# A change to a kernel

A Trainium2 kernel in raw Bass. Each change is traced through the code before it is run; then its result is given, and at the end why.

## The inputs

From the reference program:

~~~python
kernel_name = 'mk_gnn_ffn_d4_gnn_r16_22e692'
~~~

The reference program's inputs, by name, type and shape:

~~~text
x: float32 [3125, 256]
src: int32 [50000]
dst: int32 [50000]
edge_attr_256: float32 [50000, 256]
L0_gnn_W: float32 [256, 8, 32]
L0_gnn_att_src: float32 [8, 32]
L0_gnn_att_dst: float32 [8, 32]
L0_gnn_bias: float32 [256]
L0_ffn_gate_w: float32 [256, 16]
L0_ffn_gate_b: float32 [16]
L0_ffn_w1: float32 [16, 256, 512]
L0_ffn_b1: float32 [16, 512]
L0_ffn_w2: float32 [16, 512, 256]
L0_ffn_b2: float32 [16, 256]
L0_ffn_gamma: float32 [256]
L0_ffn_beta: float32 [256]
L1_gnn_W: float32 [8, 256, 32]
L1_gnn_a_src: float32 [8, 32]
L1_gnn_a_dst: float32 [8, 32]
L1_ffn_Wr: float32 [256, 8]
L1_ffn_br: float32 [8]
L1_ffn_W1: float32 [8, 256, 512]
L1_ffn_b1: float32 [8, 512]
L1_ffn_W2: float32 [8, 512, 256]
L1_ffn_b2: float32 [8, 256]
L1_ffn_gamma: float32 [256]
L1_ffn_beta: float32 [256]
L2_gnn_W1: float32 [256, 8, 32]
L2_gnn_a_src1: float32 [8, 32]
L2_gnn_a_dst1: float32 [8, 32]
L2_gnn_b1: float32 [256]
L2_gnn_W2: float32 [256, 1, 256]
L2_gnn_a_src2: float32 [1, 256]
L2_gnn_a_dst2: float32 [1, 256]
L2_gnn_b2: float32 [256]
L2_ffn_W_gat: float32 [256, 16]
L2_ffn_att_src: float32 [4, 4]
L2_ffn_att_dst: float32 [4, 4]
L2_ffn_b_gat: float32 [16]
L2_ffn_ln_gamma: float32 [16]
L2_ffn_ln_beta: float32 [16]
L2_ffn_W1: float32 [4, 256, 512]
L2_ffn_b1: float32 [4, 512]
L2_ffn_W2: float32 [4, 512, 256]
L2_ffn_b2: float32 [4, 256]
L2_ffn_edge_index: int32 [2, 65536]
L3_gnn_Wq: float32 [256, 256]
L3_gnn_bq: float32 [256]
L3_gnn_Wk: float32 [256, 256]
L3_gnn_bk: float32 [256]
L3_gnn_Wv: float32 [256, 256]
L3_gnn_bv: float32 [256]
L3_gnn_We: float32 [256, 256]
L3_gnn_Ws: float32 [256, 256]
L3_gnn_bs: float32 [256]
L3_ffn_Wr: float32 [256, 8]
L3_ffn_br: float32 [8]
L3_ffn_W1: float32 [8, 256, 256]
L3_ffn_b1: float32 [8, 256]
L3_ffn_g1: float32 [8, 256]
L3_ffn_be1: float32 [8, 256]
L3_ffn_m1: float32 [8, 256]
L3_ffn_v1: float32 [8, 256]
L3_ffn_W2: float32 [8, 256, 256]
L3_ffn_b2: float32 [8, 256]
L3_ffn_g2: float32 [8, 256]
L3_ffn_be2: float32 [8, 256]
L3_ffn_m2: float32 [8, 256]
L3_ffn_v2: float32 [8, 256]
L3_ffn_Wo: float32 [8, 256, 256]
L3_ffn_bo: float32 [8, 256]
~~~

## The kernel

This version passes the check below. Parts that the changes do not touch are left out, as marked.

~~~python
import math
from contextlib import ExitStack
import numpy as np
import concourse.bass as bass
from concourse import mybir
F32 = mybir.dt.float32
BF16 = mybir.dt.bfloat16
I32 = mybir.dt.int32
U32 = mybir.dt.uint32
ALU = mybir.AluOpType
ACT = mybir.ActivationFunctionType
AX = mybir.AxisListType
P = 128
N_NODES = 3125
D = 256
DC = D // P
NT = -(-N_NODES // P)
NPAD = NT * P
LAST = N_NODES - (NT - 1) * P
N_EDGES = 50000
HEADS = 8
C = D // HEADS
ROW = D + HEADS
STEPS = (N_EDGES + NT * (P - 1)) // P + 1
BATCH = 8
SLOTS = 4
KK = P // HEADS
# ... lines 28 to 33 stand in the diff
NEG = -1.0e30
UN = 5
assert NT % UN == 0
CK = 16
# ... lines 38 to 41 left out
PIECES = 3
MOE_T = (2 * NPAD + MOE_E * (P - 1)) // P
HC = C + 1
HW = HEADS * HC
RW = HW + HEADS
assert STEPS % (2 * CK) == 0 and CK * HEADS == P and CK == 4 * GR
class Phase:
    def __init__(self, nc, name):
        self.nc, self.name, self.stack = nc, name, ExitStack()
# ... lines 51 to 55 left out
    def sb(self, name, shape, dt=F32):
        return self.stack.enter_context(self.nc.sbuf_tensor(f"{self.name}_{name}", shape, dt))
    def psum(self, name, shape, dt=F32):
        return self.stack.enter_context(self.nc.psum_tensor(f"{self.name}_{name}", shape, dt))
    def sem(self, name):
        return self.stack.enter_context(self.nc.semaphore(f"{self.name}_{name}"))
class Chain:
    def __init__(self, eng, sem):
        self.eng, self.sem, self.n = eng, sem, 0
# ... lines 65 to 110 left out
            def _(sp):
                full = (NT - 1) * P
                sp.dma_start(K.x[:, 0:NT - 1, :], x_in[0:full, :].rearrange("(t p) d -> p t d", p=P)).then_inc(x_in_sem, 16)
                sp.wait_ge(x_zero, 1)
                sp.dma_start(K.x[0:LAST, NT - 1, :], x_in[full:N_NODES, :]).then_inc(x_in_sem, 16)
                sp.wait_ge(x_in_sem, 32)
def edge_schedule(nc, K, src, dst, unused_rows):
    G4 = 4
    KP = STEPS // G4
    NCH, CH = 125, N_EDGES // 125
    SHIFTS = 7
    with Phase(nc, "sched") as ph:
        pad_d = [nc.dram_tensor(f"{s}_pad", (EPAD // P, P), I32, kind="Internal").ap() for s in ("src", "dst")]
# ... lines 124 to 159 left out
        rows = ph.sb("rows", [KP, G4, 2, P])
# ... lines 161 to 169 left out
        last = ph.sb("last", [KP, G4, P])
# ... lines 171 to 175 left out
        pads, ld, made, dv, offs, rdy = (ph.sem(s) for s in ("pads", "ld", "made", "dv", "offs", "rdy"))
# ... lines 177 to 180 left out
        with nc.Block() as block:
# ... lines 182 to 234 left out
            def _(act):
                act.wait_ge(zeros_set, 1)
                for n in range(16):
                    act.dma_start(unused_rows.rearrange("r d -> (r d)").rearrange("(n p q) -> n p q", n=16, p=P)[n], zeros[:]).then_inc(zeroed, 16)
                act.wait_ge(zeroed, 256)
# ... lines 240 to 336 left out
            def _(pe):
# ... lines 338 to 340 left out
                for n, frm in enumerate((rel, bad, None, idc, last)):
# ... lines 342 to 345 left out
                    for g in range(G4):
                        rows_of = rows[:, g, 0, :] if frm is None else frm[:, g, :]
                        turned = nc.tensor.transpose(ps_tab[:, g * KP:(g + 1) * KP], rows_of, K.ident[0:KP, 0:KP])
                    turned.then_inc(tab_done, 1)
def norm_stats(nc, dve, ch, y, ph, stats_done, var_ready, std_ready, eps, stat, mean, rstd, a, b):
    with dve.Fori(0, NT // UN) as i:
        for u in range(UN):
            nc.vector.bn_stats(stat[:, bass.ds(i * UN + u, 1), :].rearrange("p a s -> p (a s)"),
# ... lines 354 to 360 stand in the diff
    ch.link(nc.vector.scalar_tensor_tensor(rstd[:], b[:], 0.25, b[:], ALU.mult, ALU.mult))
# ... lines 362 to 368 stand in the diff
    ch.link(nc.vector.tensor_scalar(b[:], b[:], -0.5, 1.5, ALU.mult, ALU.add))
    ch.link(nc.vector.tensor_tensor(rstd[:], b[:], rstd[:], ALU.mult))
def norm_and_transpose(nc, K, name, y, xn, xnT, norm=True):
    with Phase(nc, name) as ph:
        stat = ph.sb("stat", [P, NT, 6])
        mean, rstd, a, b = (ph.sb(s, [P, NT]) for s in ("mean", "rstd", "a", "b"))
        ps = [ph.psum(f"ps{u}", [P, DC, P]) for u in range(UN)]
        stats_done, var_ready, std_ready, dv, xn_ready, turned, kept = (
            ph.sem(s) for s in ("stats_done", "var_ready", "std_ready", "dv", "xn_ready", "turned", "kept"))
        with nc.Block() as block:
# ... lines 379 to 391 left out
            def _(pe):
                for t in range(NT):
# ... lines 394 to 399 left out
                    last.then_inc(turned, 1)
            @block.scalar
            def _(act):
                if norm:
                    act.wait_ge(var_ready, 1)
                    nc.scalar.activation(b[:], a[:], ACT.Sqrt).then_inc(std_ready, 1)
                with act.Fori(0, NT // UN) as i:
# ... lines 407 to 412 stand in the diff
            return stack.enter_context(nc.sbuf_tensor(name, shape, dt))
        self.x = sb("x", [P, NT, D])
        self.ident = sb("ident", [P, P])
        self.ones = sb("ones", [P, P])
        self.col = sb("col", [P, P])
        self.row = sb("row", [P, 1])
# ... lines 419 to 433 left out
        self.of_tile = sb("of_tile", [P, CK])
        self.of_head = sb("of_head", [P, HEADS])
# ... lines 436 to 442 stand in the diff
        prod = ph.sb("prod", [P, 2, DC, D])
# ... lines 444 to 449 stand in the diff
        with nc.Block() as block:
            @block.gpsimd
            def _(pool):
                nc.gpsimd.memset(h[:, :, 0:HW].rearrange("p t (h c) -> p t h c", c=HC)[:, :, :, C], 1.0).then_inc(ones_set, 1)
            @block.sync
            def _(sp):
# ... lines 456 to 464 left out
                with sp.Fori(0, NT // UN) as i:
                    sp.wait_ge(h_kept, i * UN + UN)
                    sp.dma_start(h_rows[bass.ds(i * UN * P, UN * P), :].rearrange("(t p) d -> p t d", p=P),
                                 h[:, bass.ds(i * UN, UN), 0:RW]).then_inc(stored, 16)
                sp.wait_ge(stored, 16 * (NT // UN))
# ... lines 470 to 476 stand in the diff
                        ch.note(nc.vector.tensor_tensor(prod[:, a, c, :], w[:, c, 0:D], a_b[:, a, :], ALU.mult))
# ... lines 478 to 481 left out
                for a in range(2):
# ... lines 483 to 488 stand in the diff
                for j in range(PIECES):
                    piece = adp[:, 0:NT, j, :]
# ... lines 491 to 494 left out
                if own is not None:
                    ch.link(nc.vector.tensor_tensor(own[:], h[:, :, HW:RW], near, ALU.add))
# ... lines 497 to 504 stand in the diff
                        last = nc.tensor.matmul(ps[t % UN][:], xnT[:, c, t * P:(t + 1) * P], w[:, c, :], start=(c == 0), stop=(c == DC - 1))
# ... lines 506 to 517 stand in the diff
    MW = HW + (HEADS if loops else 0)
    NG4 = CK // GR
# ... lines 520 to 522 left out
    with Phase(nc, name) as ph:
# ... lines 524 to 529 left out
        lg = ph.sb("lg", [P, 2, CK, HEADS])
# ... lines 531 to 535 left out
        top = ph.sb("top", [HEADS, 2, 2 * CK])
# ... lines 537 to 570 left out
            def _(sp):
                for c in range(NCK):
                    if c >= 2:
                        sp.wait_ge(hotT_built, c - 1)
                    sp.dma_start(rel_b[:, c % 2, :], over_partitions(K.rel_rows[c * CK:(c + 1) * CK, :].rearrange("s e -> (s e)"))).then_inc(rel_in[c % 2], 16)
# ... lines 576 to 814 left out
    _, ids = nc.values_load_multi_w_load_instructions(K.blk_row[0:1, bass.ds(c * CK, CK)], engines=(engine,), min_val=0, max_val=NT,
                                                            skip_runtime_bounds_check_because="edge_schedule counts the blocks that a step is past: 0 to NT whatever the edges are")
    return ids
def segment_softmax(nc, K, name, L):
    with Phase(nc, name) as ph:
# ... lines 820 to 831 left out
        PAIR = 4
        ps = [ph.psum(f"ps{u}", [P, PAIR, P]) for u in range(2)]
# ... lines 834 to 836 left out
        turned, lt_kept, dv, col_ready, row_ready, carry_ready, init_ready, maxed, turned2, L_less, ex = (
            ph.sem(s) for s in ("turned", "lt_kept", "dv", "col_ready", "row_ready", "carry_ready", "init_ready", "maxed", "turned2", "L_less", "ex"))
        groups = [range(g, min(g + PAIR, RUN)) for g in range(0, RUN, PAIR)]
# ... lines 840 to 842 left out
            def _(sp):
                for kk in range(KK):
                    sp.dma_start(keys[kk * HEADS:(kk + 1) * HEADS, :],
                                 over_partitions(K.keys_d[0, kk * RUNE:kk * RUNE + RUNE + 2], HEADS)).then_inc(keyin, 16)
# ... lines 847 to 874 left out
            def _(pool):
                for q, gs in enumerate(groups):
                    nc.gpsimd.tensor_copy(ft[:, gs[0] * P:(gs[-1] + 1) * P].rearrange("p (g k h) -> p g k h", k=KK, h=HEADS),
                                          by_run[:, gs[0]:gs[-1] + 1]).then_inc(packed, 1)
            @block.scalar
            def _(act):
                for q, gs in enumerate(groups):
                    act.wait_ge(turned, q + 1)
                    nc.scalar.copy(lt[:, gs[0] * P:(gs[-1] + 1) * P].rearrange("p (g e) -> p g e", e=P), ps[q % 2][:, 0:len(gs), :]).then_inc(lt_kept, 1)
                act.wait_ge(L_less, len(groups))
                nc.scalar.activation(L[:], L[:], ACT.Exp)
# ... lines 886 to 928 left out
def aggregate_values(nc, K, name, L, accs, edge_rows):
    assert CK == 2 * BATCH
    with Phase(nc, name) as ph:
# ... lines 932 to 934 left out
        PSL = 8
        ps = [ph.psum(f"ps{m}", [P, ROW]) for m in range(PSL)]
# ... lines 937 to 940 left out
            def _(sp):
                for n in range(NB):
                    if n >= SLOTS:
                        sp.wait_ge(weighed, n - SLOTS + 1)
                    sp.dma_start(stage[:, n % SLOTS], edge_rows[n * BATCH:(n + 1) * BATCH].rearrange("s p d -> p s d")).then_inc(gathered[n % SLOTS], 16)
# ... lines 946 to 973 left out
            def _(pool):
                nc.gpsimd.memset(accs[1], 0.0).then_inc(zeroed, 1)
# ... lines 976 to 997 left out
    acc = accs[0]
    with Phase(nc, name) as ph:
        r = ph.sb("r", [P, NT, HEADS])
        dv = ph.sem("dv")
# ... lines 1002 to 1013 left out
def finish_gat(nc, K, name, acc, eps, bias, out, relu=False, add=True, own_rows=None, own=None):
    with Phase(nc, name) as ph:
# ... lines 1016 to 1020 left out
        dv, bias_in, own_in, biased, to_exp, exp_made = (ph.sem(s) for s in ("dv", "bias_in", "own_in", "biased", "to_exp", "exp_made"))
        with nc.Block() as block:
            if bias is not None:
                @block.sync
                def _(sp):
                    sp.dma_start(b[:], over_partitions(bias)).then_inc(bias_in, 16)
                    if own_rows is not None:
                        sp.dma_start(own_h[:], own_rows.rearrange("(t p) d -> p t d", p=P)[:, :, 0:HW]).then_inc(own_in, 16)
            if own_rows is not None:
                @block.scalar
                def _(act):
                    act.wait_ge(to_exp, 1)
                    nc.scalar.activation(share[:], share[:], ACT.Exp).then_inc(exp_made, 1)
            if bias is not None and add and not relu:
                @block.gpsimd
                def _(pool):
                    pool.wait_ge(bias_in, 16)
                    nc.gpsimd.tensor_tensor(out[:], out[:], b[:].unsqueeze(1).to_broadcast([P, NT, D]), ALU.add).then_inc(biased, 1)
            @block.vector
            def _(dve):
# ... lines 1041 to 1043 left out
                flat = res[:, :, 0:D]
# ... lines 1045 to 1077 left out
def gat_layer(nc, K, name, w_view, att, att_heads, eps, bias, src_x=None, dst_x=None, relu=False, add=True, norm=True, loops=False):
    h_rows = nc.dram_tensor(f"{name}_h_rows", (NPAD, RW), F32, kind="Internal").ap()
    src_x = K.x if src_x is None else src_x
    dst_x = K.x if dst_x is None else dst_x
    with Phase(nc, name + "_attn") as keep:
        adp = keep.sb("adp", [P, NT + 1, PIECES, HEADS], BF16)
        own = keep.sb("own", [P, NT, HEADS]) if loops else None
# ... lines 1085 to 1092 stand in the diff
GT = 5
GN = GT * P
# ... lines 1095 to 1104 stand in the diff
            @block.sync
            def _(sp):
                sp.dma_start(w[:], wr.rearrange("(c p) e -> p c e", p=P)).then_inc(w_in, 16)
# ... lines 1108 to 1120 stand in the diff
def top2_gates(nc, K, name, lg, E, gates):
    with Phase(nc, name) as ph:
# ... lines 1123 to 1128 left out
        dv, gap_ready, exp_ready = ph.sem("dv"), ph.sem("gap_ready"), ph.sem("exp_ready")
# ... lines 1130 to 1151 left out
            def _(act):
                act.wait_ge(gap_ready, 1)
                nc.scalar.activation(gap[:], gap[:], ACT.Exp).then_inc(exp_ready, 1)
# ... lines 1155 to 1157 left out
        dv, less, ex = ph.sem("dv"), ph.sem("less"), ph.sem("ex")
# ... lines 1159 to 1169 left out
            def _(act):
                act.wait_ge(less, 1)
                nc.scalar.activation(lg[:], lg[:], ACT.Exp).then_inc(ex, 1)
def global_gates(nc, K, name, xnT, wr, br, capacity, gates, picked_w, picked):
    E = 8
# ... lines 1175 to 1183 left out
        row = ph.sb("row", [1, E + 2])
        ps = ph.psum("ps", [P, 64])
        w_in, dv, feat_ready, made, to_exp, ex, row_ready, spread = (
            ph.sem(n) for n in ("w_in", "dv", "feat_ready", "made", "to_exp", "ex", "row_ready", "spread"))
        with nc.Block() as block:
            @block.sync
            def _(sp):
                sp.dma_start(w[:], wr.rearrange("(c p) e -> p c e", p=P)).then_inc(w_in, 16)
                sp.dma_start(b[:], br.rearrange("(a e) -> a e", a=1)).then_inc(w_in, 16)
# ... lines 1193 to 1238 left out
            def _(act):
                for n in range(3):
                    act.wait_ge(to_exp, n + 1)
                    part = r[1][:] if n < 2 else r[1][:, 0:1]
                    nc.scalar.activation(part, part, ACT.Exp).then_inc(ex, 1)
def gated_bias(nc, K, name, gates, E, b2, acc, residual):
    TG = 4
# ... lines 1246 to 1249 left out
        groups = [range(g, min(g + TG, NT)) for g in range(0, NT, TG)]
        pairs = [range(t, min(t + 2, NT)) for t in range(0, NT, 2)]
        assert len(groups) < len(bank) and TG * P == 2 * D
        b_in, turned, kept, made, added = (ph.sem(n) for n in ("b_in", "turned", "kept", "made", "added"))
        with nc.Block() as block:
            @block.sync
            def _(sp):
                sp.dma_start(b[:], b2).then_inc(b_in, 16)
# ... lines 1258 to 1272 left out
            def _(act):
                for g, ts in enumerate(groups):
                    act.wait_ge(turned, g + 1)
                    nc.scalar.copy(gT[:, ts[0]:ts[-1] + 1, :].rearrange("e t p -> e (t p)"), bank[g][0:E, 0:len(ts) * P]).then_inc(kept, 1)
# ... lines 1277 to 1286 left out
def experts(nc, K, name, xnT, acc, gates, E, w1, b1, w2, func, F, picked=None, af=None):
# ... lines 1288 to 1301 left out
        claimed, h_made, h_kept, y_done, added = (ph.sem(n) for n in ("claimed", "h_made", "h_kept", "y_done", "added"))
# ... lines 1303 to 1395 left out
    E = MOE_E
# ... lines 1397 to 1405 left out
        keep = ph.sb("keep", [P, E, NT])
        upto = ph.sb("upto", [P, E, NT])
        at = ph.sb("at", [P, NT, E])
# ... lines 1409 to 1419 left out
        last = ph.sb("last", [1, E])
        ps_within = ph.psum("ps_within", [P, NT, E])
        ps_total = ph.psum("ps_total", [P, NT, E])
        dv, gap_ready, exp_ready, both_made, counted = (ph.sem(s) for s in ("dv", "gap_ready", "exp_ready", "both_made", "counted"))
# ... lines 1424 to 1482 left out
            def _(act):
                act.wait_ge(gap_ready, 1)
                nc.scalar.activation(gap[:], gap[:], ACT.Exp).then_inc(exp_ready, 1)
            @block.tensor
            def _(pe):
                pe.wait_ge(both_made, 1)
                nc.tensor.matmul(ps_within[:].rearrange("p t e -> p (t e)"), later[:], both[:].rearrange("p t e -> p (t e)"), start=True, stop=True)
                nc.tensor.matmul(ps_total[:].rearrange("p t e -> p (t e)"), K.ones[:], both[:].rearrange("p t e -> p (t e)"), start=True, stop=True).then_inc(counted, 1)
def dispatch_pairs(nc, K, name, gates, b2, slot, acc, pair_rows):
    E = MOE_E
# ... lines 1493 to 1495 left out
        ps = [ph.psum(f"ps{m}", [P, D]) for m in range(4)]
        psg = [ph.psum(f"psg{m}", [E, P]) for m in range(4)]
        sent = [ph.sem(f"sent{g}") for g in range(NT // UN)]
        b_in, turned, kept, made, added = (ph.sem(n) for n in ("b_in", "turned", "kept", "made", "added"))
        with nc.Block() as block:
            @block.gpsimd
            def _(pool):
                for t in range(NT):
                    for a in range(2):
                        nc.gpsimd.indirect_dma_start(out=pair_rows, out_offset=bass.IndirectOffsetOnAxis(ap=slot[:, a, t:t + 1], axis=0),
                                                     in_=acc[:, t, :], in_offset=None).then_inc(sent[t // UN], 16)
                for g in range(NT // UN):
                    pool.wait_ge(sent[g], 32 * UN)
            @block.sync
            def _(sp):
                sp.dma_start(b[:], b2).then_inc(b_in, 16)
# ... lines 1512 to 1525 left out
            def _(act):
                for t in range(NT):
                    act.wait_ge(turned, t + 1)
                    nc.scalar.copy(gT[:, t, :], psg[t % 4][:]).then_inc(kept, 1)
            @block.vector
            def _(dve):
                for t in range(NT):
                    dve.wait_ge(sent[t // UN], 32 * UN)
                    dve.wait_ge(made, t + 1)
                    nc.vector.tensor_tensor(acc[:, t, :], acc[:, t, :], ps[t % 4][:], ALU.add).then_inc(added, 1)
def sorted_experts(nc, K, name, plan, pair_rows, out_rows, w1, b1, w2, func):
    E, F, R, NB = MOE_E, 512, MOE_R, 4
# ... lines 1538 to 1555 left out
        w_in, b_in, w_ready, x_turned, x_kept, h_made, h_kept, h_turned, hT_made, y_made, y_kept = (
            ph.sem(n) for n in ("w_in", "b_in", "w_ready", "x_turned", "x_kept", "h_made", "h_kept", "h_turned", "hT_made", "y_made", "y_kept"))
# ... lines 1558 to 1688 left out
            def _(sp):
                af.load(sp)
            @block.gpsimd
            def _(pool):
                for n in range(2 * NT):
                    t, a = n // 2, n % 2
                    if n >= NB:
                        pool.wait_ge(added, n - NB + 1)
                    nc.gpsimd.indirect_dma_start(out=y[:, n % NB, :], out_offset=None, in_=out_rows,
                                                 in_offset=bass.IndirectOffsetOnAxis(ap=slot[:, a, t:t + 1], axis=0)).then_inc(y_in[n % NB], 16)
# ... lines 1699 to 1713 left out
    def __init__(self, ph):
        self.expert = ph.sb("tile_expert", [1, MOE_T], I32)
        self.shelf = ph.sb("tile_shelf", [1, MOE_T], I32)
        self.need = ph.sb("tile_need", [1, MOE_T], I32)
        self.last = ph.sb("expert_last", [1, MOE_E], I32)
class Affine:
    def __init__(self, nc, ff, gamma, beta):
        self.nc, self.gamma, self.beta = nc, gamma, beta
        self.stat = ff.sb("stat", [P, NT, 6])
        self.gb = ff.sb("gb", [P, 2, D])
    def sems(self, ph):
        self.gb_in, self.stats_done = ph.sem("gb_in"), ph.sem("stats_done")
# ... lines 1726 to 1731 left out
    def stats(self, y, t):
        self.nc.vector.bn_stats(self.stat[:, t, :], y[:, t, :])
def norm_affine_add(nc, K, name, y, af):
    with Phase(nc, name) as ph:
        stat, gb = af.stat, af.gb
        mean, rstd, a, b = (ph.sb(s, [P, NT]) for s in ("mean", "rstd", "a", "b"))
        var_ready, std_ready, dv, scaled = (ph.sem(s) for s in ("var_ready", "std_ready", "dv", "scaled"))
        with nc.Block() as block:
            @block.vector
            def _(dve):
                ch = Chain(dve, dv)
                row_scales(nc, dve, ch, var_ready, std_ready, 1e-5, stat, mean, rstd, a, b)
                with dve.Fori(0, NT // UN) as i:
                    for u in range(UN):
                        t = bass.ds(i * UN + u, 1)
                        flat = y[:, t, :].rearrange("p a s -> p (a s)")
# ... lines 1748 to 1754 left out
            def _(act):
                act.wait_ge(var_ready, 1)
                nc.scalar.activation(b[:], a[:], ACT.Sqrt).then_inc(std_ready, 1)
# ... lines 1758 to 1761 left out
            def _(dve):
                nc.vector.tensor_tensor(K.x[:], K.x[:], y[:], ALU.add)
def edge_layer(nc, K, name, w, b, edge_attr):
    SCALE = 1.0 / math.sqrt(C)
    kv_rows = nc.dram_tensor(f"{name}_kv_rows", (NPAD, 2 * D), F32, kind="Internal").ap()
    val_rows = nc.dram_tensor(f"{name}_val_rows", (STEPS, P, D), F32, kind="Internal").ap()
    with Phase(nc, name + "_attn") as keep:
        L = keep.sb("L", [P, STEPS, HEADS])
        with Phase(nc, name + "_q") as qk:
# ... lines 1771 to 1791 stand in the diff
        with nc.Block() as block:
            @block.sync
            def _(sp):
# ... lines 1795 to 1797 left out
                for t in range(NT):
                    sp.wait_ge(kept, 2 * t + 2)
                    sp.dma_start(kv_rows[t * P:(t + 1) * P, :], kv[:, t % 2, :]).then_inc(stored[t % 2], 16)
                for m in range(2):
# ... lines 1802 to 1809 stand in the diff
                        for a, n in enumerate(pair):
# ... lines 1811 to 1819 stand in the diff
                    nc.vector.tensor_tensor(q[:, t, :], ps[2 * (t % 2)][:, 0, :], bs[:, 0, :], ALU.add).then_inc(added, 1)
                    nc.vector.tensor_tensor(K.x[:, t, :], K.x[:, t, :], ps[2 * (t % 2)][:, 1, :], ALU.add).then_inc(kept, 1)
# ... lines 1822 to 1824 left out
                    nc.vector.tensor_tensor(kv[:, t % 2, :].rearrange("p (a f) -> p a f", a=2), ps[2 * (t % 2) + 1][:], bs[:, 1:3, :], ALU.add).then_inc(kept, 1)
# ... lines 1826 to 1995 left out
def three_layer_experts(nc, K, name, xnT, acc, gates, E, w, vec):
# ... lines 1997 to 2001 left out
    with Phase(nc, name) as ph:
# ... lines 2003 to 2013 left out
        v_in, dv, var_ready, std_ready, vec_ready, claimed, h_made, h_kept, y_done, added, pair_set = (
            ph.sem(n) for n in ("v_in", "dv", "var_ready", "std_ready", "vec_ready", "claimed", "h_made", "h_kept", "y_done", "added", "pair_set"))
# ... lines 2016 to 2018 left out
        with nc.Block() as block:
# ... lines 2020 to 2105 left out
            def _(act):
# ... lines 2107 to 2109 left out
                def pair(j):
                    act.wait_ge(pair_set, j * 4 + 4)
                    for v in range(PER):
                        u = j * PER + v
                        act.wait_ge(y_done, u * GT + (Y0 - GT))
                        for l in range(2):
                            for n in range(TA):
                                f, half = n // 2, n % 2
                                act.wait_ge(h_made, u * (2 * TA) + l * TA + n + 1)
                                nc.scalar.activation(hT[l][:, v % 2, f, half * HALF:(half + 1) * HALF], psa[n % NA][:], ACT.Relu,
                                                     bias=sc_pair[:, 1, l, v // NG, f:f + 1], scale=sc_pair[:, 0, l, v // NG, f:f + 1]).then_inc(h_kept, 1)
                pairs(act, pair)
G_EDGES = 65536
GH, GE = 4, 4
GV = GH * GE + GH
# ... lines 2125 to 2140 stand in the diff
        a_b = ph.sb("a_b", [P, 2, W])
        prod = ph.sb("prod", [P, 2, DC, W])
        top = ph.sb("top", [P, GH])
        top_h = ph.sb("top_h", [GH, 1])
# ... lines 2145 to 2150 stand in the diff
        w_in, w_ready, dv, made, top_ready, turned, diag_ready, spread, nb_ready, stored = (
            ph.sem(s) for s in ("w_in", "w_ready", "dv", "made", "top_ready", "turned", "diag_ready", "spread", "nb_ready", "stored"))
        with nc.Block() as block:
            @block.sync
            def _(sp):
                sp.dma_start(w[:, :, 0:W], w_gat.rearrange("(c p) f -> p c f", p=P)).then_inc(w_in, 16)
                for a in range(2):
                    sp.dma_start(a_b[:, a], over_partitions(att[a])).then_inc(w_in, 16)
                sp.wait_ge(nb_ready, 1)
                sp.dma_start(src_rows.rearrange("(t p) f -> p t f", p=P), nb[:, :, 0:GV]).then_inc(stored, 16)
                sp.wait_ge(stored, 16)
# ... lines 2162 to 2167 stand in the diff
                        ch.note(nc.vector.tensor_tensor(prod[:, a, c], w[:, c, 0:W], a_b[:, a], ALU.mult))
# ... lines 2169 to 2174 stand in the diff
                ch.settle()
                nc.vector.tensor_reduce(top[:], nb[:, :, W:GV].rearrange("p t h -> p h t"), AX.X, ALU.max).then_inc(top_ready, 1)
                dve.wait_ge(turned, 1)
                ch.link(nc.vector.tensor_reduce(top_h[:], ps_t[:], AX.X, ALU.max))
                nc.vector.tensor_scalar(diag[:], K.ident[0:GH, 0:GH], top_h[:], None, ALU.mult).then_inc(diag_ready, 1)
                dve.wait_ge(spread, 1)
                ch.link(nc.vector.tensor_copy(top_all[:], ps_b[:]))
# ... lines 2182 to 2191 stand in the diff
                pe.wait_ge(top_ready, 1)
                nc.tensor.transpose(ps_t[:], top[:], K.ident[:]).then_inc(turned, 1)
                pe.wait_ge(diag_ready, 1)
                nc.tensor.matmul(ps_b[:], K.ones[0:GH, :], diag[:], start=True, stop=True).then_inc(spread, 1)
def gate_edges(nc, K, name, edge_index, nb, top, src_rows, agg):
# ... lines 2197 to 2199 left out
    HALF = GB // 2
    with Phase(nc, name) as ph:
# ... lines 2202 to 2223 left out
        ps = ph.psum("ps", [P, NT, GV])
# ... lines 2225 to 2227 left out
        e_in, dv, tables, lo_made, lo_turned, loT_made, lo_sent, ad_made, weighed, z_made, p_made, wide_made, summed, loops, total, zm = (
            ph.sem(s) for s in ("e_in", "dv", "tables", "lo_made", "lo_turned", "loT_made", "lo_sent", "ad_made", "weighed", "z_made", "p_made",
                                "wide_made", "summed", "loops", "total", "zm"))
# ... lines 2231 to 2389 left out
        r, mean, var, std = (ph.sb(s, [P, NT]) for s in ("r", "mean", "var", "std"))
        den = ph.sb("den", [P, NT, GH])
        lg = ph.sb("lg", [P, NT, 8])
        v_in, dv, var_ready, std_ready = (ph.sem(s) for s in ("v_in", "dv", "var_ready", "std_ready"))
        with nc.Block() as block:
            @block.sync
            def _(sp):
                for n, v in enumerate((b_gat, gamma, beta)):
                    sp.dma_start(vb[:, n], over_partitions(v)).then_inc(v_in, 16)
# ... lines 2399 to 2401 left out
                def rows(n):
                    return vb[:, n].unsqueeze(1).to_broadcast([P, NT, W])
# ... lines 2404 to 2429 left out
            def _(act):
                act.wait_ge(var_ready, 1)
                nc.scalar.activation(std[:], var[:], ACT.Sqrt).then_inc(std_ready, 1)
        top2_gates(nc, K, name + "_top2", lg, 8, gates)
def gnn_moe_program(nc, I, out):
    with ExitStack() as stack:
        stack.enter_context(nc.allow_non_contiguous_dma(reason="small tables and transposed vectors"))
        K = Kept(nc, stack)
# ... lines 2438 to 2444 left out
        def flat(a):
            return a.rearrange("h f -> (h f)")
        def feed_forward(name, body):
# ... lines 2448 to 2454 stand in the diff
                  I["L0_gnn_bias"], relu=True)
# ... lines 2456 to 2462 stand in the diff
            sorted_experts(nc, K, "l0_experts", plan, pair_rows, out_rows, I["L0_ffn_w1"], I["L0_ffn_b1"], I["L0_ffn_w2"], ACT.Relu)
            af = Affine(nc, ff, I["L0_ffn_gamma"], I["L0_ffn_beta"])
# ... lines 2465 to 2467 left out
        clear_semaphores(nc)
        gat_layer(nc, K, "l1", heads_view(I["L1_gnn_W"]), [flat(I["L1_gnn_a_src"]), flat(I["L1_gnn_a_dst"])], HEADS, 1e-8, None)
# ... lines 2470 to 2475 stand in the diff
            af = Affine(nc, ff, I["L1_ffn_gamma"], I["L1_ffn_beta"])
            experts(nc, K, "l1_experts", xnT, acc, pw, 2, I["L1_ffn_W1"], I["L1_ffn_b1"], I["L1_ffn_W2"], ACT.Gelu, 512, picked, af)
# ... lines 2478 to 2480 left out
        with Phase(nc, "l2") as l2p:
# ... lines 2482 to 2484 left out
            gat_layer(nc, K, "l2b", rows_view(I["L2_gnn_W2"]), [flat(I["L2_gnn_a_src2"]), flat(I["L2_gnn_a_dst2"])], 1, 1e-16,
                      I["L2_gnn_b2"], src_x=mid, norm=False, loops=True)
# ... lines 2487 to 2493 stand in the diff
            add_to_x(nc, K, "l2_out", acc)
# ... lines 2495 to 2497 left out
        edge_layer(nc, K, "l3", {n: I["L3_gnn_W" + n] for n in "qkves"}, {n: I["L3_gnn_b" + n] for n in "qkvs"}, I["edge_attr_256"])
# ... lines 2499 to 2505 stand in the diff
                                {n: I["L3_ffn_" + n] for n in ("b1", "g1", "be1", "m1", "v1", "b2", "g2", "be2", "m2", "v2")})
# ... lines 2507 to 2512 left out
                def _(sp):
                    full = (NT - 1) * P
                    sp.dma_start(out[0:full, :].rearrange("(t p) d -> p t d", p=P), K.x[:, 0:NT - 1, :]).then_inc(out_stored, 16)
                    sp.dma_start(out[full:N_NODES, :], K.x[0:LAST, NT - 1, :]).then_inc(out_stored, 16)
                    sp.wait_ge(out_stored, 32)
# ... lines 2518 to 2532 left out
~~~

## The check

Each version is built for the chip and then run in the instruction-level simulator with its race detector on. The run must end, and the outputs must be finite and agree with the reference within bounds. A version can fail by a data race, a semaphore race, a deadlock, NaN or inf, wrong values, a read of memory that it has not written, or a refusal by the build. The simulator fills memory that was never written with NaN and refuses most reads of bytes that still belong to an earlier tile.

## Change 1, to the kernel above

~~~diff
--- before.py
+++ after.py
@@ -28,6 +28,9 @@
 RUN = STEPS // KK
 RUNE = RUN * P
 NB = STEPS // BATCH
+HEAD_TILES = 10
+AHEAD = 2
+NORM_GROUPS = [range(0, HEAD_TILES), range(HEAD_TILES, NT)]
 assert STEPS == 416 and STEPS % (BATCH * SLOTS) == 0 and STEPS % KK == 0
 TAB = STEPS + BATCH
 EPAD = (STEPS + NT + 2) * P
@@ -354,7 +357,7 @@
                                y[:, bass.ds(i * UN + u, 1), :].rearrange("p a s -> p (a s)")).then_inc(stats_done, 1)
     dve.wait_ge(stats_done, NT)
     row_scales(nc, dve, ch, var_ready, std_ready, eps, stat, mean, rstd, a, b)
-def row_scales(nc, dve, ch, var_ready, std_ready, eps, stat, mean, rstd, a, b):
+def row_scales(nc, dve, ch, var_ready, std_ready, eps, stat, mean, rstd, a, b, turn=1):
     ch.note(nc.vector.tensor_tensor(a[:], stat[:, :, 1], stat[:, :, 4], ALU.add))
     ch.link(nc.vector.tensor_tensor(b[:], stat[:, :, 1], stat[:, :, 4], ALU.subtract))
     ch.note(nc.vector.tensor_scalar(mean[:], a[:], 0.5, None, ALU.mult))
@@ -362,7 +365,7 @@
     ch.link(nc.vector.tensor_tensor(a[:], stat[:, :, 2], stat[:, :, 5], ALU.add))
     ch.link(nc.vector.scalar_tensor_tensor(b[:], a[:], 1.0 / D, rstd[:], ALU.mult, ALU.add))
     nc.vector.tensor_scalar(a[:], b[:], eps, None, ALU.add).then_inc(var_ready, 1)
-    dve.wait_ge(std_ready, 1)
+    dve.wait_ge(std_ready, turn)
     ch.link(nc.vector.reciprocal(rstd[:], b[:]))
     ch.link(nc.vector.tensor_tensor(b[:], rstd[:], rstd[:], ALU.mult))
     ch.link(nc.vector.tensor_tensor(b[:], b[:], a[:], ALU.mult))
@@ -407,6 +410,44 @@
                     for u in range(UN):
                         act.wait_ge(turned, i * UN + u + 1)
                         nc.scalar.copy(xnT[:, :, bass.ds((i * UN + u) * P, P)], ps[u][:]).then_inc(kept, 1)
+class TileNorm:
+    def __init__(self, nc, ph, y, xn, xnT, eps, groups, depth, ident):
+        self.nc, self.y, self.xn, self.xnT, self.eps, self.groups, self.ident = nc, y, xn, xnT, eps, groups, ident
+        self.stat = ph.sb("norm_stat", [P, NT, 6])
+        self.mean, self.rstd, self.a, self.b = (ph.sb("norm_" + s, [P, NT]) for s in ("mean", "rstd", "a", "b"))
+        self.ps = [ph.psum(f"ps_turned{u}", [P, DC, P]) for u in range(depth)]
+        self.stats_done, self.var_ready, self.std_ready, self.dv, self.xn_ready, self.turned, self.kept = (
+            ph.sem("norm_" + s) for s in ("stats_done", "var_ready", "std_ready", "dv", "xn_ready", "turned", "kept"))
+        self.chain = None
+    def stats(self, dve, g):
+        if self.chain is None:
+            self.chain = Chain(dve, self.dv)
+        for t in self.groups[g]:
+            self.nc.vector.bn_stats(self.stat[:, t, :], self.y[:, t, :]).then_inc(self.stats_done, 1)
+    def rows(self, dve, g):
+        ts = self.groups[g]
+        at = slice(ts[0], ts[-1] + 1)
+        dve.wait_ge(self.stats_done, ts[-1] + 1)
+        row_scales(self.nc, dve, self.chain, self.var_ready, self.std_ready, self.eps, self.stat[:, at, :],
+                   self.mean[:, at], self.rstd[:, at], self.a[:, at], self.b[:, at], g + 1)
+        for t in ts:
+            self.nc.vector.tensor_scalar(self.xn[:, t, :], self.y[:, t, :], self.mean[:, t:t + 1], self.rstd[:, t:t + 1],
+                                         ALU.subtract, ALU.mult).then_inc(self.xn_ready, 1)
+    def root(self, act, g):
+        at = slice(self.groups[g][0], self.groups[g][-1] + 1)
+        act.wait_ge(self.var_ready, g + 1)
+        self.nc.scalar.activation(self.b[:, at], self.a[:, at], ACT.Sqrt).then_inc(self.std_ready, 1)
+    def turn(self, pe, t, ready=True):
+        if ready:
+            pe.wait_ge(self.xn_ready, t + 1)
+        if t >= len(self.ps):
+            pe.wait_ge(self.kept, t + 1 - len(self.ps))
+        for c in range(DC):
+            last = self.nc.tensor.transpose(self.ps[t % len(self.ps)][:, c, :], self.xn[:, t, c * P:(c + 1) * P], self.ident)
+        last.then_inc(self.turned, 1)
+    def keep(self, act, t):
+        act.wait_ge(self.turned, t + 1)
+        self.nc.scalar.copy(self.xnT[:, :, t * P:(t + 1) * P], self.ps[t % len(self.ps)][:]).then_inc(self.kept, 1)
 class Kept:
     def __init__(self, nc, stack):
         def sb(name, shape, dt=F32):
@@ -436,7 +477,7 @@
         self.head_of = sb("head_of", [HEADS, CK, HEADS])
         self.keys_d = nc.dram_tensor("keys", (1, STEPS * P + 2), F32, kind="Internal").ap()
         self.rel_rows = nc.dram_tensor("rel_rows", (STEPS, P), BF16, kind="Internal").ap()
-def project(nc, K, name, xnT, w_view, att, att_heads, h_rows, adp, own):
+def norm_project(nc, K, name, y, xn, xnT, norm, w_view, att, att_heads, h_rows, adp, own):
     with Phase(nc, name) as ph:
         w = ph.sb("w", [P, DC, D + 2 * HEADS])
         a_b = ph.sb("a_b", [P, 2, D])
@@ -444,6 +485,7 @@
         red = ph.sb("red", [P, 2, DC, att_heads])
         h = ph.sb("h", [P, NT, RW + HEADS])
         rest = ph.sb("rest", [P, NT, HEADS])
+        nt = TileNorm(nc, ph, y, xn, xnT, 1e-5, NORM_GROUPS, AHEAD + 1, K.ident[:])
         ps = [ph.psum(f"ps{u}", [P, D + 2 * HEADS]) for u in range(UN)]
         w_in, w_ready, dv, projected, h_kept, stored, ones_set = (
             ph.sem(s) for s in ("w_in", "w_ready", "dv", "projected", "h_kept", "stored", "ones_set"))
@@ -470,7 +512,11 @@
             @block.vector
             def _(dve):
                 ch = Chain(dve, dv)
+                if norm:
+                    nt.stats(dve, 0)
                 ch.note(nc.vector.memset(adp[:, NT], 0.0))
+                if norm:
+                    nt.rows(dve, 0)
                 dve.wait_ge(w_in, 16 * w_loads(w_view))
                 for a in range(2):
                     for c in range(DC):
@@ -483,6 +529,9 @@
                     to = w[:, :, D + a * HEADS:D + (a + 1) * HEADS]
                     frm = red[:, a] if att_heads == HEADS else red[:, a].to_broadcast([P, DC, HEADS])
                     nc.vector.tensor_copy(to, frm).then_inc(w_ready, 1)
+                if norm:
+                    nt.stats(dve, 1)
+                    nt.rows(dve, 1)
                 dve.wait_ge(h_kept, NT)
                 near = h[:, :, RW:RW + HEADS]
                 left = near
@@ -497,8 +546,13 @@
                     nc.vector.scalar_tensor_tensor(own[:], own[:], 0.2, own[:], ALU.mult, ALU.max)
             @block.tensor
             def _(pe):
+                for t in range(AHEAD):
+                    nt.turn(pe, t, norm)
                 pe.wait_ge(w_ready, 2)
                 for t in range(NT):
+                    if t + AHEAD < NT:
+                        nt.turn(pe, t + AHEAD, norm)
+                    pe.wait_ge(nt.kept, t + 1)
                     if t >= UN:
                         pe.wait_ge(h_kept, t + 1 - UN)
                     for c in range(DC):
@@ -506,12 +560,18 @@
                     last.then_inc(projected, 1)
             @block.scalar
             def _(act):
-                with act.Fori(0, NT // UN) as i:
-                    for u in range(UN):
-                        act.wait_ge(projected, i * UN + u + 1)
-                        row = h[:, bass.ds(i * UN + u, 1), :]
-                        nc.scalar.copy(row[:, :, 0:HW].rearrange("p a (h c) -> p (a h) c", c=HC)[:, :, 0:C], ps[u][:, 0:D].rearrange("p (h c) -> p h c", c=C))
-                        nc.scalar.copy(row[:, :, HW:RW + HEADS].rearrange("p a d -> p (a d)"), ps[u][:, D:D + 2 * HEADS]).then_inc(h_kept, 1)
+                if norm:
+                    nt.root(act, 0)
+                for t in range(AHEAD):
+                    nt.keep(act, t)
+                for t in range(NT):
+                    if t + AHEAD < NT:
+                        if norm and t + AHEAD == HEAD_TILES:
+                            nt.root(act, 1)
+                        nt.keep(act, t + AHEAD)
+                    act.wait_ge(projected, t + 1)
+                    nc.scalar.copy(h[:, t, 0:HW].rearrange("p (h c) -> p h c", c=HC)[:, :, 0:C], ps[t % UN][:, 0:D].rearrange("p (h c) -> p h c", c=C))
+                    nc.scalar.copy(h[:, t, HW:RW + HEADS], ps[t % UN][:, D:D + 2 * HEADS]).then_inc(h_kept, 1)
 def w_loads(w_view):
     return sum(len(w_view(c)) for c in range(DC)) + 2
 def gat_edges(nc, K, name, h_rows, adp, acc, loops):
@@ -1085,8 +1145,7 @@
         with Phase(nc, name + "_nodes") as nodes:
             xnT = nodes.sb("xnT", [P, DC, NPAD])
             xn = nodes.sb("xn", [P, NT, D]) if norm else src_x
-            norm_and_transpose(nc, K, name + "_norm", src_x, xn, xnT, norm)
-            project(nc, K, name + "_proj", xnT, w_view, att, att_heads, h_rows, adp, own)
+            norm_project(nc, K, name + "_proj", src_x, xn, xnT, norm, w_view, att, att_heads, h_rows, adp, own)
         acc = keep.sb("acc", [P, NT + 1, HW + (HEADS if loops else 0)])
         gat_edges(nc, K, name + "_edges", h_rows, adp, acc, loops)
         finish_gat(nc, K, name + "_fin", acc, eps, bias, dst_x, relu, add, h_rows if loops else None, own)
@@ -1095,10 +1154,11 @@
 HALF = GN // 2
 NG = NT // GT
 Y0 = 2 * NG * GT
-def router_logits(nc, K, name, xnT, wr, br, E, lg):
+def norm_router(nc, K, name, y, xn, xnT, wr, br, E, lg):
     with Phase(nc, name) as ph:
         w = ph.sb("w", [P, DC, E])
         b = ph.sb("b", [P, E])
+        nt = TileNorm(nc, ph, y, xn, xnT, 1e-5, NORM_GROUPS, AHEAD + 1, K.ident[:])
         ps = ph.psum("ps", [P, NT, E])
         w_in, made = ph.sem("w_in"), ph.sem("made")
         with nc.Block() as block:
@@ -1108,13 +1168,28 @@
                 sp.dma_start(b[:], over_partitions(br)).then_inc(w_in, 16)
             @block.tensor
             def _(pe):
+                for t in range(AHEAD):
+                    nt.turn(pe, t)
                 pe.wait_ge(w_in, 32)
                 for t in range(NT):
+                    if t + AHEAD < NT:
+                        nt.turn(pe, t + AHEAD)
+                    pe.wait_ge(nt.kept, t + 1)
                     for c in range(DC):
                         last = nc.tensor.matmul(ps[:, t, :], xnT[:, c, t * P:(t + 1) * P], w[:, c, :], start=(c == 0), stop=(c == DC - 1))
                 last.then_inc(made, 1)
+            @block.scalar
+            def _(act):
+                for t in range(NT):
+                    for g, ts in enumerate(NORM_GROUPS):
+                        if t == ts[0]:
+                            nt.root(act, g)
+                    nt.keep(act, t)
             @block.vector
             def _(dve):
+                for g in range(len(NORM_GROUPS)):
+                    nt.stats(dve, g)
+                    nt.rows(dve, g)
                 dve.wait_ge(w_in, 32)
                 dve.wait_ge(made, 1)
                 nc.vector.tensor_tensor(lg[:], ps[:], b[:].unsqueeze(1).to_broadcast([P, NT, E]), ALU.add)
@@ -1771,21 +1846,20 @@
             q = qk.sb("q", [P, NT + 1, D])
             with Phase(nc, name + "_nodes") as nodes:
                 xnT = nodes.sb("xnT", [P, DC, NPAD])
-                with Phase(nc, name + "_xn") as xnp:
-                    xn = xnp.sb("xn", [P, NT, D])
-                    norm_and_transpose(nc, K, name + "_norm", K.x, xn, xnT)
-                node_projections(nc, K, name + "_proj", xnT, w, b, q, kv_rows)
+                xn = nodes.sb("xn", [P, NT, D])
+                node_projections(nc, K, name + "_proj", xn, xnT, w, b, q, kv_rows)
             edge_values(nc, K, name + "_edge", w["e"], edge_attr, kv_rows, val_rows, q, L, SCALE)
         segment_softmax(nc, K, name + "_soft", L)
         accs = [keep.sb(f"acc{n}", [P, NT + 1, ROW])[:] for n in range(2)]
         aggregate_values(nc, K, name + "_agg", L, accs, val_rows)
         finish_edges(nc, K, name + "_fin", accs, 1e-16)
-def node_projections(nc, K, name, xnT, w, b, q, kv_rows):
+def node_projections(nc, K, name, xn, xnT, w, b, q, kv_rows):
     order = ["q", "k", "v", "s"]
     with Phase(nc, name) as ph:
         ws = ph.sb("w", [P, len(order), DC, D])
         bs = ph.sb("b", [P, len(order), D])
         kv = ph.sb("kv", [P, 2, 2 * D])
+        nt = TileNorm(nc, ph, K.x, xn, xnT, 1e-5, NORM_GROUPS, AHEAD + 1, K.ident[:])
         ps = [ph.psum(f"ps{m}", [P, 2, D]) for m in range(4)]
         w_in, made, kept, added = (ph.sem(s) for s in ("w_in", "made", "kept", "added"))
         stored = [ph.sem(f"stored{m}") for m in range(2)]
@@ -1802,8 +1876,13 @@
                     sp.wait_ge(stored[m], 16 * ((NT + 1 - m) // 2))
             @block.tensor
             def _(pe):
+                for t in range(AHEAD):
+                    nt.turn(pe, t)
                 pe.wait_ge(w_in, 32 * len(order))
                 for t in range(NT):
+                    if t + AHEAD < NT:
+                        nt.turn(pe, t + AHEAD)
+                    pe.wait_ge(nt.kept, t + 1)
                     if t >= 2:
                         pe.wait_ge(kept, 2 * t - 2)
                     for m, pair in enumerate(((0, 3), (1, 2))):
@@ -1811,9 +1890,21 @@
                             for c in range(DC):
                                 last = nc.tensor.matmul(ps[2 * (t % 2) + m][:, a, :], xnT[:, c, t * P:(t + 1) * P], ws[:, n, c, :], start=(c == 0), stop=(c == DC - 1))
                         last.then_inc(made, 1)
+            @block.scalar
+            def _(act):
+                for t in range(NT):
+                    if t == 0:
+                        nt.root(act, 0)
+                    if t == AHEAD:
+                        nt.root(act, 1)
+                    nt.keep(act, t)
             @block.vector
             def _(dve):
                 nc.vector.memset(q[:, NT, :], 0.0)
+                for g in range(len(NORM_GROUPS)):
+                    nt.stats(dve, g)
+                    nt.rows(dve, g)
+                dve.wait_ge(nt.xn_ready, NT)
                 dve.wait_ge(w_in, 32 * len(order))
                 for t in range(NT):
                     dve.wait_ge(made, 2 * t + 1)
@@ -2125,16 +2216,16 @@
 GTILES = G_EDGES // P
 GB = 8
 SHIFT_ROOM = 50.0
-def gate_graph(nc, K, name, xnT, w_gat, att, b_gat, gamma, beta, edge_index, gates):
+def gate_graph(nc, K, name, y, xn, xnT, w_gat, att, b_gat, gamma, beta, edge_index, gates):
     src_rows = nc.dram_tensor(f"{name}_src_rows", (NPAD, GV), F32, kind="Internal").ap()
     with Phase(nc, name) as keep:
         nb = keep.sb("nb", [P, NT, GV + 2 * GH])
         agg = keep.sb("agg", [P, NT, GV])
         top = keep.sb("top", [P, GH])
-        gate_nodes(nc, K, name + "_nodes", xnT, w_gat, att, nb, top, src_rows)
+        gate_nodes(nc, K, name + "_nodes", y, xn, xnT, w_gat, att, nb, top, src_rows)
         gate_edges(nc, K, name + "_edges", edge_index, nb, top, src_rows, agg)
         gate_scores(nc, K, name + "_scores", agg, b_gat, gamma, beta, gates)
-def gate_nodes(nc, K, name, xnT, w_gat, att, nb, top_all, src_rows):
+def gate_nodes(nc, K, name, y, xn, xnT, w_gat, att, nb, top_all, src_rows):
     W = GH * GE
     with Phase(nc, name) as ph:
         w = ph.sb("w", [P, DC, GV + GH])
@@ -2145,6 +2236,7 @@
         diag = ph.sb("diag", [GH, GH])
         z = ph.sb("z", [P, NT, GH])
         HB = 13
+        nt = TileNorm(nc, ph, y, xn, xnT, 1e-5, NORM_GROUPS, AHEAD + 1, K.ident[:])
         ps = [ph.psum(f"ps{m}", [P, HB, GV + GH]) for m in range(2)]
         ps_t = ph.psum("ps_t", [GH, P])
         ps_b = ph.psum("ps_b", [P, GH])
@@ -2162,6 +2254,8 @@
             @block.vector
             def _(dve):
                 ch = Chain(dve, dv)
+                nt.stats(dve, 0)
+                nt.rows(dve, 0)
                 dve.wait_ge(w_in, 48)
                 for a in range(2):
                     for c in range(DC):
@@ -2169,6 +2263,8 @@
                 ch.settle()
                 for a in range(2):
                     nc.vector.tensor_reduce(w[:, :, W + a * GH:W + (a + 1) * GH], prod[:, a].rearrange("p c (h f) -> p c h f", h=GH), AX.X, ALU.add).then_inc(w_ready, 1)
+                nt.stats(dve, 1)
+                nt.rows(dve, 1)
                 dve.wait_ge(made, 1)
                 ch.note(nc.vector.tensor_copy(nb[:, 0:HB, 0:GV + GH], ps[0][:]))
                 ch.note(nc.vector.tensor_copy(nb[:, HB:NT, 0:GV + GH], ps[1][:, 0:NT - HB, :]))
@@ -2182,10 +2278,22 @@
                 ch.link(nc.vector.tensor_tensor(z[:], nb[:, :, GV:GV + GH], top_all[:].unsqueeze(1).to_broadcast([P, NT, GH]), ALU.add))
                 ch.link(nc.vector.scalar_tensor_tensor(nb[:, :, GV + GH:GV + 2 * GH], z[:], 0.2, z[:], ALU.mult, ALU.max))
                 nc.vector.tensor_scalar(nb[:, :, GV + GH:GV + 2 * GH], nb[:, :, GV + GH:GV + 2 * GH], SHIFT_ROOM, None, ALU.subtract).then_inc(nb_ready, 1)
+            @block.scalar
+            def _(act):
+                for t in range(NT):
+                    for g, ts in enumerate(NORM_GROUPS):
+                        if t == ts[0]:
+                            nt.root(act, g)
+                    nt.keep(act, t)
             @block.tensor
             def _(pe):
+                for t in range(AHEAD):
+                    nt.turn(pe, t)
                 pe.wait_ge(w_ready, 2)
                 for t in range(NT):
+                    if t + AHEAD < NT:
+                        nt.turn(pe, t + AHEAD)
+                    pe.wait_ge(nt.kept, t + 1)
                     for c in range(DC):
                         last = nc.tensor.matmul(ps[t // HB][:, t % HB, :], xnT[:, c, t * P:(t + 1) * P], w[:, c, :], start=(c == 0), stop=(c == DC - 1))
                 last.then_inc(made, 1)
@@ -2448,7 +2556,6 @@
             with Phase(nc, name) as ff:
                 acc = ff.sb("acc", [P, NT, D])
                 xnT = ff.sb("xnT", [P, DC, NPAD])
-                norm_and_transpose(nc, K, name + "_norm", K.x, acc, xnT)
                 body(ff, acc, xnT)
         clear_semaphores(nc)
         gat_layer(nc, K, "l0", rows_view(I["L0_gnn_W"]), [flat(I["L0_gnn_att_src"]), flat(I["L0_gnn_att_dst"])], HEADS, 1e-16,
@@ -2456,7 +2563,7 @@
         def l0(ff, acc, xnT):
             E = 16
             g, lg = ff.sb("g", [P, NT, E]), ff.sb("lg", [P, NT, E])
-            router_logits(nc, K, "l0_route", xnT, I["L0_ffn_gate_w"], I["L0_ffn_gate_b"], E, lg)
+            norm_router(nc, K, "l0_route", K.x, acc, xnT, I["L0_ffn_gate_w"], I["L0_ffn_gate_b"], E, lg)
             w, slot, plan = ff.sb("w", [P, 2, NT]), ff.sb("slot", [P, 2, NT], U32), PairPlan(ff)
             route_pairs(nc, K, "l0_pairs", lg, g, w, slot, plan)
             dispatch_pairs(nc, K, "l0_send", g, I["L0_ffn_b2"], slot, acc, pair_rows)
@@ -2470,6 +2577,7 @@
         def l1(ff, acc, xnT):
             E = 8
             g, pw, picked = ff.sb("g", [P, NT, E]), ff.sb("pw", [P, NT, 2]), ff.sb("picked", [1, 2], I32)
+            norm_and_transpose(nc, K, "l1f_norm", K.x, acc, xnT)
             capacity = float(math.ceil(N_NODES * 1.25 / E))
             global_gates(nc, K, "l1_route", xnT, I["L1_ffn_Wr"], I["L1_ffn_br"], capacity, g, pw, picked)
             gated_bias(nc, K, "l1_b2", g, E, I["L1_ffn_b2"], acc, True)
@@ -2487,7 +2595,7 @@
         def l2(ff, acc, xnT):
             E = 8
             g = ff.sb("g", [P, NT, E])
-            gate_graph(nc, K, "l2_gate", xnT, I["L2_ffn_W_gat"], [flat(I["L2_ffn_att_src"]), flat(I["L2_ffn_att_dst"])],
+            gate_graph(nc, K, "l2_gate", K.x, acc, xnT, I["L2_ffn_W_gat"], [flat(I["L2_ffn_att_src"]), flat(I["L2_ffn_att_dst"])],
                        I["L2_ffn_b_gat"], I["L2_ffn_ln_gamma"], I["L2_ffn_ln_beta"], I["L2_ffn_edge_index"], g)
             gated_bias(nc, K, "l2_b2", g[:, :, 0:GE], GE, I["L2_ffn_b2"], acc, False)
             experts(nc, K, "l2_experts", xnT, acc, g, GE, I["L2_ffn_W1"], I["L2_ffn_b1"], I["L2_ffn_W2"], ACT.Gelu, 512)
@@ -2499,7 +2607,7 @@
         def l3(ff, acc, xnT):
             E = 8
             g, lg = ff.sb("g", [P, NT, E]), ff.sb("lg", [P, NT, E])
-            router_logits(nc, K, "l3_route", xnT, I["L3_ffn_Wr"], I["L3_ffn_br"], E, lg)
+            norm_router(nc, K, "l3_route", K.x, acc, xnT, I["L3_ffn_Wr"], I["L3_ffn_br"], E, lg)
             softmax_gates(nc, K, "l3_soft", lg, E, g)
             gated_bias(nc, K, "l3_bo", g, E, I["L3_ffn_bo"], acc, False)
             three_layer_experts(nc, K, "l3_experts", xnT, acc, g, E, [I["L3_ffn_" + n] for n in ("W1", "W2", "Wo")],
~~~

### Trace

1. Hunks in order.
 - Constants: `HEAD_TILES = 10`, `AHEAD = 2`, and `NORM_GROUPS` as tiles 0-9 and 10-24.
 - `row_scales` gains `turn=1`, and its wait becomes `std_ready, turn`.
 - New class `TileNorm`: SBUF stat, mean, rstd, a, b; `depth` PSUM tiles [P,2,128]; seven semaphores.
 - `project` becomes `norm_project`: DVE, PE and ACT streams are interleaved with the normalisation; ACT's Fori is unrolled.
 - `gat_layer` drops `norm_and_transpose`.
 - `router_logits` becomes `norm_router`, with a new ACT block.
 - `edge_layer` and `node_projections`: `xn` now lives in `nodes`, with a new ACT block and added DVE work.
 - `gate_graph` and `gate_nodes` get the same treatment.
 - `feed_forward` drops its norm call; `l1` gains one; `l0`, `l2`, `l3` pass `K.x, acc`.

2. PSUM space. `norm_project` has `ps` UN = 5 tiles of D+16 = 272 fp32 = 1088 B, plus AHEAD+1 = 3 tiles of 1024 B. Do tiles take whole banks? The kernel holds `PSL = 8` tiles of [P, ROW] = 264 fp32 = 1056 B. Packed end to end, the second of them would run from 1056 to 2112, across the 2 KiB boundary that the Trainium skill's PSUM page forbids a matmul output to cross. So such tiles start on their own banks, and 5 + 3 = 8 banks just fit. Those 8 `PSL` tiles also show that no enclosing object holds a bank. `gate_nodes`: 3 + 2 + 1 + 1 = 7, with 13*24*4 = 1248 B per `ps`. `node_projections`: 3 + 4 = 7. `norm_router`: 3 + 1, with 25*16*4 = 1600 B. All fit.

3. Could two 1 KiB turned tiles share a bank, so that PE writes tile 1 while ACT reads tile 0? The allocator lines are not printed. The old `norm_and_transpose` declares five identical [P, DC, P] tiles, with PE and ACT rotating over them under the same kind of overlap. Together with the whole-bank evidence of step 2 this points to bank padding, but it is an inference.

4. Space in SBUF. The largest growth is in `edge_layer`, where `xn` (25*256*4 = 25600 B) now overlaps the projection buffers. Known terms: x 25600, L 416*8*4 = 13312, q 26*1024 = 26624, xnT 25600, xn 25600, w 8192, b 4096, kv 4096, norm about 1000. The sum is about 134,000 B against roughly 208 KiB. Some fields of `Kept` are unseen, but the margin is large.

5. `row_scales` on slices. `rows(g)` passes `self.stat[:, at, :]` and `self.a[:, at]`, which are APs, and the function indexes them again with `[:]` and `[:, :, 1]`. Indexing an AP again already occurs, as in `row[:, :, 0:HW]`. Group 0 waits `stats_done` 10 and group 1 waits 25, after 10 and 25 increments from `bn_stats`. The chain is `nt.dv` alone, so its count is not mixed with `ch`. The groups' columns 0:10 and 10:25 are disjoint.

6. The Sqrt handshake. DVE writes `a`, then `.then_inc(var_ready, 1)`. `root(act, g)` waits g+1, writes `b[:, at]` and increments `std_ready`; DVE waits `turn` = g+1. For g = 0 the values are 1 and 1, for g = 1 they are 2 and 2. `var_ready` cannot reach 2 before DVE has passed its wait on `std_ready` 1. The xn instructions read `rstd` after a closing `ch.link`. With the default `turn=1`, `norm_stats` and `norm_affine_add` keep their meaning.

7. Deadlock in `norm_project`, norm on.
 - Start: DVE does stats 0 and rows 0, which ACT's `root(act, 0)` serves first. PE turns 0 and 1, ACT keeps 0 and 1, then PE waits `w_ready` 2. DVE reaches that without needing group 1.
 - PE t=0: `turn(2)` waits only xn_ready 3 (2 < 3, no kept wait), then kept 1, matmul, projected 1. ACT t=0: keep(2), then projected 1.
 - Middle, t=7: PE turns 9, waiting xn_ready 10 and kept 7. Keep(6) sits in ACT iteration 4, behind projected 4, so it is reachable.
 - t=8: ACT calls `root(act, 1)` after projected 8. PE has issued matmul 7 by then and is at turn(10), waiting xn_ready 11. DVE's rows 1 needs only root 1. No cycle.
 - t=20: PE waits `h_kept` 16, from ACT iteration 15, behind projected 16. Open.
 - t=23 and 24 skip the look-ahead; kept 24 and 25 come from ACT iterations 21 and 22.

8. Hazards there. PE writing `ps[t % 3]` waits kept t-2, the release of tile t-3: tile 3 waits kept 1. PE reading xnT tile t waits kept t+1. Matmuls on `ps[t % UN]` wait h_kept t-4. ACT's second copy carries the increment and follows the first on ACT's strict FIFO; the pairing of the two copies is unchanged, only unrolled. The first copy's range `[:, :, 0:C]` leaves column C for the pool memset, as before.

9. norm off (`l2b`): `xn = src_x`, and `turn(pe, t, norm)` skips `xn_ready`. Roots, stats and rows are skipped on both engines, so no one waits on an increment that never comes. `mid` is filled by an earlier phase.

10. `norm_router`. DVE does groups 0 and 1 in a row, needing only roots. ACT keeps 0-9, does root 1 at t=10, then keeps on. PE's turn(10) at t=8 waits xn_ready 11; ACT needs turned 1-10 before root 1, and turn(9) happens at PE t=7, before PE blocks. Could PE at t=7 be held by kept 8? Keep(7) precedes root 1. So it closes. Each logits group is two consecutive matmuls with `start=(c == 0)`; transposes between groups go to other banks, so they clear no bits of an open group. DVE reads `ps` only after `made`.

11. `node_projections`. ACT does root 1 at t=2, before keep(2). Then PE may stall at turn(3), but DVE reaches var_ready 2 with no dependence on PE, so nothing locks. The sharp access is DVE later writing `K.x[:, t, :]`, which `bn_stats` and the xn instructions read. Is that write-after-read ordered on DVE itself? `dve.wait_ge(nt.xn_ready, NT)` covers the xn reads, and `stats_done` covers `bn_stats`. The wait on `made` adds a path through PE. The hazard closes. `ps` reuse still waits `kept` 2t-2.

12. `gate_nodes`. DVE makes w_ready 2 between the groups; ACT's keep(0) onward needs turned, and PE, after turns 0 and 1, needs w_ready, which needs root 0 only. Rows 1 needs root 1 at ACT t=10, after turned 10 (PE t=7, whose kept 8 is met). `made` follows all 25 tiles. Matmuls accumulate only in `ps`, and `ps_t` and `ps_b` have their own banks.

13. Removed calls. `l0`, `l2` and `l3` each write `acc` and `xnT` in their first phase, before `gated_bias` or the experts use them. `l1` calls `norm_and_transpose` before `global_gates`. Does the eps agree? Its value inside `norm_and_transpose` is among left-out lines; 1e-5 matches `norm_affine_add`, and even a different small eps would change normalised rows little at ordinary variances.

14. Operands: per-partition scalars [P,1] from SBUF, fp32 transposes to PSUM and ACT copies from PSUM are legal, and no GPSIMD instruction is added on PSUM. New names carry a `norm_` prefix within their phase.

15. Weighing: no fault was found. The riskiest new access is the DVE write of K.x in `node_projections`, closed by `dve.wait_ge(nt.xn_ready, NT)`. Remaining doubt lies with the PSUM allocator and unseen lines. The forecast is a pass.

Verdict before the run: it passes the check (chance of passing: 86 in 100).

### Result

The version passed the check. It also gave the right result on a Trainium2 chip.

## Why change 1 passed

A near version deadlocked:

~~~text
DeadlockException: Deadlock detected!
simulate(): machine quiescent with 61 timeline(s) still parked — deadlock:
  core 0 I-42796: parked on SemWait { wait: SyncWait { sync_type: semaphore, id: 191, ant_name: Some("l3_proj_kept"), wait_mode: sem_ge_imm, wait_value: Some(2), wait_reg: None }, receive_overhead_ns: 0 }
  core 0 I-42887: parked on SemWait { wait: SyncWait { sync_type: semaphore, id: 191, ant_name: Some("l3_proj_kept"), wait_mode: sem_ge_imm, wait_value: Some(2), wait_reg: None }, receive_overhead_ns: 29 }
[cut]
~~~

From that version to this one:

~~~diff
--- before.py
+++ after.py
@@ -1894,7 +1894,8 @@
             def _(act):
                 for t in range(NT):
-                    for g, ts in enumerate(NORM_GROUPS):
-                        if t == ts[0]:
-                            nt.root(act, g)
+                    if t == 0:
+                        nt.root(act, 0)
+                    if t == AHEAD:
+                        nt.root(act, 1)
                     nt.keep(act, t)
             @block.vector
~~~

The tightest place is `node_projections`, where PE depends on DVE. PE runs `pe.wait_ge(kept, 2 * t - 2)`, so t = 2 needs 2, and DVE raises `kept` only after both groups pass `nt.rows(dve, g)`. Group 1 waits for `std_ready` 2, which only ACT's `nt.root(act, 1)` gives.

The passing version calls it at `if t == AHEAD:`, t = 2, after keeps 0 and 1. Those need only turns 0 and 1, which PE issues before its loop. Root 1 needs `var_ready` 2, which DVE reaches once root 0 is done. DVE then goes on to raise `kept`.

The near version called root 1 at `t == ts[0]`, t = 10, behind keep(9), which needs turn 9. PE issues that in trip 7, but it parks in trip 2. So ACT waits for PE, PE for DVE and DVE for ACT.

The message shows two waits on `l3_proj_kept` at 2. They are likely PE's at t = 2 and `sp.wait_ge(kept, 2 * t + 2)` at t = 0. The rule is in the code: each engine's stream waits in its written order. The remaining timelines are cut from the message.

The trace in hindsight. Step 11 decided it, with an incomplete reason: it saw root 1 at t = 2 but never followed PE's wait on the phase's `kept` to DVE's `rows` of group 1, the dependence that locks the near version. Its "PE may stall at turn(3)" is false: turn(3) needs `xn_ready` 4 and `nt.kept` 1, both reachable without root 1. PE can be held behind root 1 at `nt.kept` 3, in trip 2. Step 15's riskiest access, the K.x write, was not the fragile place. Step 14's claim that the new names carry a `norm_` prefix is false for the PSUM tiles, which are named `ps_turned{u}`; no other printed name in those phases matches them, so nothing hangs on it.

Step 3 inferred bank padding, step 4 assumed the unseen fields fit, and step 13 guessed the unseen eps. The pass and the chip result settle that this version builds and agrees within bounds; they do not show the allocator's rule.

To carry over. When normalisation is interleaved with a projection whose PSUM release waits on the vector engine, check that every scalar-engine step the vector engine needs first stands before any keep that needs the tensor engine to pass that release.
